# Low-part weight splitting collected on VectorE, with single weight semaphores and a later up-projection split

A Trainium2 kernel in raw Bass, reviewed for correctness before it was run.

## The reference

~~~python
import numpy as np
import jax
import jax.numpy as jnp
def _softmax(x, axis=-1):
    return jax.nn.softmax(x, axis=axis)
def _gelu(x):
    return jax.nn.gelu(x, approximate=True)
def _silu(x):
    return jax.nn.silu(x)
def _sigmoid(x):
    return jax.nn.sigmoid(x)
def _layernorm(x, axis=-1, eps=1e-05):
    m = jnp.mean(x, axis=axis, keepdims=True)
    v = jnp.var(x, axis=axis, keepdims=True)
    return (x - m) / jnp.sqrt(v + eps)
def _scatter_add(tgt, idx, src, axis=0):
    return tgt.at[idx].add(src)
def _segment_sum(src, seg, n):
    return jax.ops.segment_sum(src, seg, n)
kernel_name = 'mk_cond_seq_d2_seqx_r2_ed7e4c'
def setup_inputs(seed: int=0):
    np.random.seed(seed)
    _w = jnp.asarray
    def _rec_inputs():
        import jax
        import jax.numpy as jnp
        _rk = jax.random.key(seed)
        x = -1.528e-05 + 0.9999 * jax.random.normal(jax.random.fold_in(_rk, 1), (128, 128, 1024), jnp.float32)
        _lenS = 128 - jax.random.randint(jax.random.fold_in(_rk, 7), (128,), 0, max(1, 128 // 4) + 1, jnp.int32)
        _lenS2 = 128 - jax.random.randint(jax.random.fold_in(_rk, 8), (128,), 0, max(1, 128 // 4) + 1, jnp.int32)
        itok_B_1_2 = jax.random.randint(jax.random.fold_in(_rk, 11), (128,), 1, 3, jnp.int32)
        return (x, itok_B_1_2)
    x, itok_B_1_2 = _rec_inputs()
    def _L0_cond_setup():
        import jax, jax.numpy as jnp
        import numpy as np
        H = 1024
        K = 512
        R = 3
        B = 8
        S = 1024
        LN_EPS = 1e-05
        key = jax.random.key(seed)
        ks = jax.random.split(key, 8)
        sd_d = 1.0 / np.sqrt(H)
        sd_u = 1.0 / np.sqrt(K)
        return {'role': jax.random.randint(ks[0], (B,), 0, R), 'hidden_states': jax.random.normal(ks[1], (B, S, H), dtype=jnp.float32), 'W_down': jax.random.uniform(ks[2], (R, H, K), jnp.float32, -sd_d, sd_d), 'b_down': jax.random.uniform(ks[3], (R, K), jnp.float32, -sd_d, sd_d), 'W_up': jax.random.uniform(ks[4], (R, K, H), jnp.float32, -sd_u, sd_u), 'b_up': jax.random.uniform(ks[5], (R, H), jnp.float32, -sd_u, sd_u), 'gamma': jnp.ones((R, H), jnp.float32), 'beta': jnp.zeros((R, H), jnp.float32)}
    _L0_cond_all = _L0_cond_setup()
    _L0_cond_in = {k: v for k, v in _L0_cond_all.items() if k in ('W_down', 'b_down', 'W_up', 'b_up', 'gamma', 'beta')}
    del _L0_cond_all
    def _L1_cond_setup():
        import jax, jax.numpy as jnp
        import numpy as np
        B, S, H = (8, 1024, 1024)
        BN = 512
        E = 3
        LN_EPS = 1e-05
        key = jax.random.key(seed)
        ks = jax.random.split(key, 8)
        stream = jax.random.randint(ks[0], (B,), 0, E, dtype=jnp.int32)
        hidden_states = jax.random.normal(ks[1], (B, S, H), dtype=jnp.float32)
        W_down = jax.random.normal(ks[2], (E, H, BN), dtype=jnp.float32) * 0.02
        b_down = jnp.zeros((E, BN), dtype=jnp.float32)
        W_up = jax.random.normal(ks[3], (E, BN, H), dtype=jnp.float32) * 0.02
        b_up = jnp.zeros((E, H), dtype=jnp.float32)
        ln_w = jnp.ones((E, H), dtype=jnp.float32)
        ln_b = jnp.zeros((E, H), dtype=jnp.float32)
        return {'stream': stream, 'hidden_states': hidden_states, 'W_down': W_down, 'b_down': b_down, 'W_up': W_up, 'b_up': b_up, 'ln_w': ln_w, 'ln_b': ln_b}
    _L1_cond_all = _L1_cond_setup()
    _L1_cond_in = {k: v for k, v in _L1_cond_all.items() if k in ('W_down', 'b_down', 'W_up', 'b_up', 'ln_w', 'ln_b')}
    del _L1_cond_all
    return {'x': x, 'itok_B_1_2': itok_B_1_2, 'L0_cond_W_down': _L0_cond_in['W_down'], 'L0_cond_b_down': _L0_cond_in['b_down'], 'L0_cond_W_up': _L0_cond_in['W_up'], 'L0_cond_b_up': _L0_cond_in['b_up'], 'L0_cond_gamma': _L0_cond_in['gamma'], 'L0_cond_beta': _L0_cond_in['beta'], 'L1_cond_W_down': _L1_cond_in['W_down'], 'L1_cond_b_down': _L1_cond_in['b_down'], 'L1_cond_W_up': _L1_cond_in['W_up'], 'L1_cond_b_up': _L1_cond_in['b_up'], 'L1_cond_ln_w': _L1_cond_in['ln_w'], 'L1_cond_ln_b': _L1_cond_in['ln_b']}
def reference(x, itok_B_1_2, L0_cond_W_down, L0_cond_b_down, L0_cond_W_up, L0_cond_b_up, L0_cond_gamma, L0_cond_beta, L1_cond_W_down, L1_cond_b_down, L1_cond_W_up, L1_cond_b_up, L1_cond_ln_w, L1_cond_ln_b):
    import jax
    import jax.numpy as jnp
    def _L0_cond_ref(role, hidden_states, W_down, b_down, W_up, b_up, gamma, beta):
        import jax, jax.numpy as jnp
        import numpy as np
        H = 1024
        K = 512
        R = 3
        B = 8
        S = 1024
        LN_EPS = 1e-05
        h = jnp.einsum('bsh,bhk->bsk', hidden_states, W_down[role]) + b_down[role][:, None, :]
        h = jax.nn.gelu(h, approximate=False)
        u = jnp.einsum('bsk,bkh->bsh', h, W_up[role]) + b_up[role][:, None, :]
        y = hidden_states + u
        mean = jnp.mean(y, axis=-1, keepdims=True)
        var = jnp.mean(jnp.square(y - mean), axis=-1, keepdims=True)
        yn = (y - mean) * jax.lax.rsqrt(var + LN_EPS)
        return yn * gamma[role][:, None, :] + beta[role][:, None, :]
    def _L1_cond_ref(stream, hidden_states, W_down, b_down, W_up, b_up, ln_w, ln_b):
        import jax, jax.numpy as jnp
        import numpy as np
        B, S, H = (8, 1024, 1024)
        BN = 512
        E = 3
        LN_EPS = 1e-05
        Wd = W_down[stream]
        bd = b_down[stream]
        Wu = W_up[stream]
        bu = b_up[stream]
        g = ln_w[stream]
        b = ln_b[stream]
        residual = hidden_states
        h = jnp.einsum('bsh,bhk->bsk', hidden_states, Wd) + bd[:, None, :]
        h = jax.nn.gelu(h, approximate=False)
        h = jnp.einsum('bsk,bkh->bsh', h, Wu) + bu[:, None, :]
        h = residual + h
        mean = jnp.mean(h, axis=-1, keepdims=True)
        var = jnp.mean(jnp.square(h - mean), axis=-1, keepdims=True)
        h = (h - mean) * jax.lax.rsqrt(var + LN_EPS)
        return h * g[:, None, :] + b[:, None, :]
    x = _L0_cond_ref(itok_B_1_2, x, L0_cond_W_down, L0_cond_b_down, L0_cond_W_up, L0_cond_b_up, L0_cond_gamma, L0_cond_beta)
    x = _L1_cond_ref(itok_B_1_2, x, L1_cond_W_down, L1_cond_b_down, L1_cond_W_up, L1_cond_b_up, L1_cond_ln_w, L1_cond_ln_b)
    return x
_drawn_inputs = setup_inputs
def setup_inputs(seed=0):
    import zlib
    import numpy as np
    out = dict(_drawn_inputs(seed))
    spreads = {'L0_cond_gamma': (1.0, 0.2),
     'L0_cond_beta': (0.0, 0.1),
     'L1_cond_b_down': (0.0, 0.308),
     'L1_cond_b_up': (0.0, 0.1),
     'L1_cond_ln_w': (1.0, 0.2),
     'L1_cond_ln_b': (0.0, 0.1)}
    factors = {'L0_cond_b_down': 8.0}
    for name, (base, spread) in spreads.items():
        noise = np.random.default_rng([zlib.crc32(name.encode()), seed]).standard_normal(out[name].shape)
        drawn = base * np.exp(spread * noise) if base else spread * noise
        out[name] = jnp.asarray(drawn.astype(out[name].dtype))
    for name, factor in factors.items():
        out[name] = (out[name] * factor).astype(out[name].dtype)
    return out
~~~

## The kernel before

This version passed the check below.

~~~python
import concourse.bass as bass
import numpy as np
from concourse import mybir
from contextlib import ExitStack
NB = 128
H = 1024
K = 512
NU = 2 * NB
XB = 4
QB = 4
OB = 2
EPS = 1e-5
class Unit:
    def __init__(self, c, j=None, m=4):
        self.c, self.j, self.m = c, j, m
    def __add__(self, d):
        return Unit(self.c + d, self.j, self.m)
    def exists(self):
        return self.j is not None or 0 <= self.c < NU
    def value(self):
        return self.c if self.j is None else self.j * self.m + self.c
    def slot(self, n):
        return self.c % n
    def lap(self, n):
        k = self.c // n + 1
        return 16 * k if self.j is None else self.j * (16 * self.m // n) + 16 * k
def routed_adapters(nc, x, itok, Wd, bd, Wu, bu, ga, be, out):
    fp32 = mybir.dt.float32
    fp32r = mybir.dt.float32r
    i32 = mybir.dt.int32
    ALU = mybir.AluOpType
    ACT = mybir.ActivationFunctionType
    ctx = ExitStack()
    with ctx:
        def sb(name, shape, dt=fp32):
            return ctx.enter_context(nc.sbuf_tensor(name, shape, dt))
        def pb(name, shape):
            return ctx.enter_context(nc.psum_tensor(name, shape, fp32))
        def sem(name):
            return ctx.enter_context(nc.semaphore(name))
        wdh = sb("wdh", [128, 8, K], fp32r)
        wdl = sb("wdl", [128, 8, K], fp32r)
        wuh = sb("wuh", [128, 4, H], fp32r)
        wul = sb("wul", [128, 4, H], fp32r)
        rwd = sb("rwd", [128, 8, K])
        rwu = sb("rwu", [128, 4, H])
        rbd = sb("rbd", [128, K])
        rbu = sb("rbu", [128, H])
        rgb = sb("rgb", [128, 2, H])
        cbd = sb("cbd", [128, K])
        cbu = sb("cbu", [128, H])
        cgb = sb("cgb", [128, 2, H])
        xt = sb("xt", [128, XB, H])
        xq = sb("xq", [128, QB, 4, 256])
        xh = sb("xh", [128, 2, H], fp32r)
        xl = sb("xl", [128, 2, H], fp32r)
        hb = sb("hb", [128, K])
        hg = sb("hg", [128, 2, K])
        hq = sb("hq", [128, 2, 4, 128])
        hh = sb("hh", [128, K], fp32r)
        hl = sb("hl", [128, K], fp32r)
        y = sb("y", [128, H])
        ot = sb("ot", [128, OB, H])
        ysum = sb("ysum", [128, 2])
        nmean = sb("nmean", [128, 2])
        ssq = sb("ssq", [128, 2])
        var = sb("var", [128, 2])
        rstd = sb("rstd", [128, 2])
        mhalf = sb("mhalf", [128, 1])
        htok = nc.dram_tensor("htok", [2, 128, K], fp32).ap()
        heps = sb("heps", [128, 1])
        ones = sb("ones", [128, 1])
        rooth = sb("rooth", [128, 1])
        it = sb("it", [128, NB + 1], i32)
        io = sb("io", [128, NB + 1], i32)
        rf, tf, kf = (ot[:, 0, (NB + 1) * n:(NB + 1) * (n + 1)] for n in range(3))
        less, oneh = (ot[:, 1, NB * n:NB * (n + 1)] for n in range(2))
        jf = sb("jf", [128, 1])
        pos = sb("pos", [128, 1])
        c_ord = sb("c_ord", [1, NU], i32)
        c_q = sb("c_q", [1, NU], i32)
        c_new = sb("c_new", [1, NU], i32)
        pD = pb("pD", [128, K])
        pU = pb("pU", [128, H])
        sq = pb("sq", [128, H])
        xT = pb("xT", [128, H])
        hT = pb("hT", [128, K])
        pC = hT
        s_it = sem("s_it")
        s_io = sem("s_io")
        s_id = sem("s_id")
        s_p = sem("s_p")
        s_oh = sem("s_oh")
        s_pc = sem("s_pc")
        s_ctl = sem("s_ctl")
        s_rd = [sem(f"s_rd{g}") for g in range(2)]
        s_ru = [sem(f"s_ru{g}") for g in range(2)]
        s_rbd = sem("s_rbd")
        s_rbu = sem("s_rbu")
        s_rgb = sem("s_rgb")
        f_wd = [sem(f"f_wd{n}") for n in range(2)]
        f_wu = [sem(f"f_wu{n}") for n in range(2)]
        f_bd = sem("f_bd")
        f_gb = sem("f_gb")
        f_bu = sem("f_bu")
        s_wdh = sem("s_wdh")
        s_wd = [sem(f"s_wd{n}") for n in range(2)]
        s_wu = [sem(f"s_wu{n}") for n in range(2)]
        s_wuh = sem("s_wuh")
        s_x = [sem(f"s_x{k}") for k in range(XB)]
        s_st = [sem(f"s_st{k}") for k in range(OB)]
        s_r = sem("s_r")
        s_cb = sem("s_cb")
        s_xq = [sem(f"s_xq{k}") for k in range(QB)]
        s_T = sem("s_T")
        s_D = sem("s_D")
        s_U = sem("s_U")
        s_hs = [sem(f"s_hs{k}") for k in range(2)]
        s_hq = [sem(f"s_hq{k}") for k in range(2)]
        s_H = sem("s_H")
        s_xh = sem("s_xh")
        s_xl = sem("s_xl")
        s_hb = sem("s_hb")
        s_hg = sem("s_hg")
        s_hh = sem("s_hh")
        s_hl = sem("s_hl")
        s_y = sem("s_y")
        s_nm = sem("s_nm")
        s_sq = sem("s_sq")
        s_var = sem("s_var")
        s_rs = sem("s_rs")
        s_n = sem("s_n")
        s_o = sem("s_o")
        s_cd = sem("s_cd")
        s_cg = sem("s_cg")
        def done(eng, s, u):
            if u.exists():
                eng.wait_ge(s, u.value() + 1)
        def quarter(eng, s, u, g):
            n = 2 * u.c + g % 2 + 1
            eng.wait_ge(s[g // 2], n if u.j is None else u.j * (2 * u.m) + n)
        def up_part(g):
            return slice(2 * (g % 2), 2 * (g % 2) + 2), slice(K * (g // 2), K * (g // 2) + K)
        def steps(eng, body):
            for c in range(4):
                body(Unit(c))
            with eng.Fori(0, NU // 4 - 2) as j:
                for m in range(4):
                    body(Unit(4 + m, j))
            for c in range(NU - 4, NU + 2):
                body(Unit(c))
        def new_phase(eng, u):
            return eng.value_load(c_new[0:1, bass.ds(u.value(), 1)], min_val=0, max_val=1)
        class Phases:
            def __init__(self, eng, name):
                self.eng = eng
                self.reg = eng.alloc_register(name)
                eng.reg_mov(self.reg, 0)
            def next(self):
                before = self.eng.snap(self.reg)
                self.eng.reg_add(self.reg, self.reg, 1)
                return before
        def low_wd(eng, u, c, n):
            done(eng, s_D, u + -1)
            for g in (2 * n, 2 * n + 1):
                eng.wait_ge(s_wdh, c * 4 + (g + 1))
                s = slice(2 * g, 2 * g + 2)
                eng.tensor_tensor(wdl[:, s, :], rwd[:, s, :], wdh[:, s, :].bitcast(fp32), ALU.subtract)\
                   .then_inc(s_wd[n], 1)
            quarter(eng, s_wd, u, 2 * n + 1)
            eng.sem_inc(f_wd[n], 1)
        def low_wu(eng, u, c, n):
            done(eng, s_U, u + -1)
            for g in (2 * n, 2 * n + 1):
                kk, nn = up_part(g)
                eng.wait_ge(s_wuh, c * 4 + (g + 1))
                eng.tensor_tensor(wul[:, kk, nn], rwu[:, kk, nn], wuh[:, kk, nn].bitcast(fp32), ALU.subtract)\
                   .then_inc(s_wu[n], 1)
            quarter(eng, s_wu, u, 2 * n + 1)
            eng.sem_inc(f_wu[n], 1)
        block = ctx.enter_context(nc.Block())
        @block.sync
        def _(eng):
            eng.dma_start(it[:, 0:NB], itok.rearrange("(a n) -> a n", a=1).broadcast_to([128, NB])).then_inc(s_it, 16)
            eng.dma_start(it[:, NB:NB + 1], itok.rearrange("(n a) -> n a", a=1)).then_inc(s_it, 16)
            eng.wait_ge(s_ctl, 1)
            pd = Phases(eng, "sp_pd")
            pu = Phases(eng, "sp_pu")
            def load_down(u):
                q = eng.value_load(c_q[0:1, bass.ds(u.value(), 1)], min_val=0, max_val=5)
                c = pd.next()
                row = bass.ds(q, 1)
                eng.wait_ge(f_bd, c + 1)
                eng.dma_start(rbd[:, :], bd[row, :].broadcast_to([128, K])).then_inc(s_rbd, 16)
                for n in range(2):
                    eng.wait_ge(f_wd[n], c + 1)
                for g in range(2):
                    for a in range(4):
                        eng.dma_start(rwd[32 * a:32 * a + 32, 4 * g:4 * g + 4, :],
                                      Wd[row, 256 * a + 128 * g:256 * a + 128 * g + 128, :]
                                      .rearrange("a (k i) n -> (a i) k n", i=32)).then_inc(s_rd[g], 16)
                eng.wait_ge(f_bu, c + 1)
                eng.dma_start(rbu[:, :], bu[row, :].broadcast_to([128, H])).then_inc(s_rbu, 16)
            def load_up(u):
                q = eng.value_load(c_q[0:1, bass.ds(u.value(), 1)], min_val=0, max_val=5)
                c = pu.next()
                row = bass.ds(q, 1)
                for n in range(2):
                    eng.wait_ge(f_wu[n], c + 1)
                for g in range(2):
                    for a in range(4):
                        eng.dma_start(rwu[32 * a:32 * a + 32, 2 * g:2 * g + 2, :],
                                      Wu[row, 128 * a + 64 * g:128 * a + 64 * g + 64, :]
                                      .rearrange("a (k i) n -> (a i) k n", i=32)).then_inc(s_ru[g], 16)
                eng.wait_ge(f_gb, c + 1)
                eng.dma_start(rgb[:, 0, :], ga[row, :].broadcast_to([128, H])).then_inc(s_rgb, 16)
                eng.dma_start(rgb[:, 1, :], be[row, :].broadcast_to([128, H])).then_inc(s_rgb, 16)
            def load_q(u, src):
                o = eng.value_load(c_ord[0:1, bass.ds(u.value(), 1)], min_val=0, max_val=NB - 1)
                k = u.slot(QB)
                done(eng, s_T, u + -QB)
                for a in range(4):
                    eng.dma_start(xq[32 * a:32 * a + 32, k, :, :],
                                  src[bass.ds(o, 1), :, 256 * a:256 * a + 256]
                                  .rearrange("a (b j) n -> (a j) b n", j=32)).then_inc(s_xq[k], 16)
            def load_t(u, src):
                o = eng.value_load(c_ord[0:1, bass.ds(u.value(), 1)], min_val=0, max_val=NB - 1)
                k = u.slot(XB)
                done(eng, s_y, u + -XB)
                eng.dma_start(xt[:, k, :], src[bass.ds(o, 1), :, :].rearrange("a p n -> (a p) n"))\
                   .then_inc(s_x[k], 16)
            def maybe_up(u):
                if u.j is None and u.c == 0:
                    load_up(u)
                elif u.exists():
                    with eng.If(new_phase(eng, u) == 1):
                        load_up(u)
            def load(u, src, before):
                t = u + -2
                load_q(u, src)
                if t.exists():
                    load_t(t, before)
                if u.j is None and u.c == 0:
                    load_down(u)
                else:
                    with eng.If(new_phase(eng, u) == 1):
                        load_down(u)
                maybe_up(u + -2)
            for c in range(8):
                load(Unit(c), x, x)
            with eng.Fori(0, NB // 4 - 2) as j:
                for m in range(4):
                    load(Unit(8 + m, j), x, x)
            for c in range(NB, NB + 4):
                eng.wait_ge(s_st[c % OB], Unit(c - NB).lap(OB))
                load(Unit(c), out, x if c < NB + 2 else out)
            with eng.Fori(0, NB // 4 - 1) as j:
                for m in range(4):
                    eng.wait_ge(s_st[m % OB], Unit(4 + m, j).lap(OB))
                    load(Unit(NB + 4 + m, j), out, out)
            for c in range(NU - 2, NU):
                load_t(Unit(c), out)
                maybe_up(Unit(c))
        @block.gpsimd
        def _(eng):
            eng.iota(io[:, 0:NB], pattern=[[1, NB]], base=0, channel_multiplier=0).then_inc(s_io, 1)
            eng.iota(io[:, NB:NB + 1], pattern=[[1, 1]], base=0, channel_multiplier=1).then_inc(s_io, 1)
            eng.memset(mhalf[:, :], -0.5).then_inc(s_id, 1)
            eng.memset(heps[:, :], H * EPS).then_inc(s_id, 1)
            eng.memset(ones[:, :], 1.0).then_inc(s_id, 1)
            eng.memset(rooth[:, :], float(H) ** 0.5).then_inc(s_id, 1)
            eng.wait_ge(s_id, 4)
            for s in (f_bu, f_wd[1], f_wu[1], f_gb):
                eng.sem_inc(s, 1)
            eng.wait_ge(s_ctl, 1)
            phases = Phases(eng, "pl_ph")
            pd = Phases(eng, "pl_pd")
            pg = Phases(eng, "pl_pg")
            pu = Phases(eng, "pl_pu")
            def low(u, ph, part, s):
                if u.j is None and u.c == 0:
                    part(eng, u, ph.next(), 1)
                elif u.exists():
                    new = new_phase(eng, u)
                    with eng.If(new == 1):
                        part(eng, u, ph.next(), 1)
                    with eng.If(new == 0):
                        eng.sem_inc(s[1], 2)
            def take_bu(u, c):
                done(eng, s_r, u + -1)
                eng.wait_ge(s_rbu, c * 16 + 16)
                eng.tensor_tensor(cbu[:, :], rbu[:, :], ones[:, 0:1].broadcast_to([128, H]), ALU.mult).then_inc(f_bu, 1)
            def take_gb(p):
                if p.exists():
                    if p.j is None and p.c == 0:
                        copy_gb(p, pg.next())
                    else:
                        with eng.If(new_phase(eng, p) == 1):
                            copy_gb(p, pg.next())
                    eng.drain().then_inc(s_cg, 1)
            def copy_gb(p, c):
                done(eng, s_o, p + -1)
                eng.wait_ge(s_rgb, c * 32 + 32)
                eng.tensor_tensor(cgb[:, 0, :], rgb[:, 0, :], rooth[:, 0:1].broadcast_to([128, H]), ALU.mult)
                eng.tensor_tensor(cgb[:, 1, :], rgb[:, 1, :], ones[:, 0:1].broadcast_to([128, H]), ALU.mult)\
                   .then_inc(f_gb, 1)
            def residual(u):
                if u.j is None and u.c == 0:
                    take_bu(u, phases.next())
                else:
                    with eng.If(new_phase(eng, u) == 1):
                        take_bu(u, phases.next())
                eng.drain().then_inc(s_cb, 1)
                done(eng, s_cb, u)
                eng.wait_ge(s_x[u.slot(XB)], u.lap(XB))
                done(eng, s_hb, u)
                eng.tensor_tensor(xt[:, u.slot(XB), :], xt[:, u.slot(XB), :], cbu[:, :], ALU.add).then_inc(s_r, 1)
            def body(i):
                if i.j is None and i.c == 0:
                    low(i, pd, low_wd, s_wd)
                if i.exists():
                    residual(i)
                low(i + -1, pu, low_wu, s_wu)
                if i.j is not None or i.c + 1 < NU:
                    low(i + 1, pd, low_wd, s_wd)
                v = i + -2
                if v.exists():
                    k = v.slot(2)
                    done(eng, s_sq, v)
                    eng.tensor_tensor(var[:, k:k + 1], ssq[:, k:k + 1], heps[:, :], ALU.add).then_inc(s_var, 1)
                    done(eng, s_var, v)
                    eng.tensor_tensor(rstd[:, k:k + 1], var[:, k:k + 1], mhalf[:, :], ALU.pow).then_inc(s_rs, 1)
                take_gb(i + -1)
            steps(eng, body)
        @block.tensor
        def _(eng):
            eng.wait_ge(s_oh, 2)
            eng.matmul(pC[0:1, 0:NB], jf[:, :], oneh[:, :], start=True, stop=True)
            eng.matmul(pC[0:1, NB:NU], rf[:, NB:NB + 1], oneh[:, :], start=True, stop=True).then_inc(s_pc, 1)
            def body(i):
                if i.exists():
                    done(eng, s_xh, i)
                    done(eng, s_xl, i)
                    done(eng, s_hb, i + -1)
                    n = 0
                    b = i.slot(2)
                    for k in range(8):
                        if k % 2 == 0:
                            quarter(eng, s_wd, i, k // 2)
                        for a, w in ((xh, wdh), (xh, wdl), (xl, wdh)):
                            last = eng.matmul(pD[:, :], a[:, b, 128 * k:128 * k + 128], w[:, k, :],
                                              start=(n == 0), stop=(n == 23))
                            n += 1
                    last.then_inc(s_D, 1)
                v = i + -2
                if v.exists():
                    done(eng, s_hh, v)
                    done(eng, s_hl, v)
                    done(eng, s_y, v + -1)
                    for m in range(2):
                        n = 0
                        for k in range(4):
                            if k % 2 == 0:
                                quarter(eng, s_wu, v, 2 * m + k // 2)
                            for a, w in ((hh, wuh), (hh, wul), (hl, wuh)):
                                last = eng.matmul(pU[:, K * m:K * m + K], a[:, 128 * k:128 * k + 128],
                                                  w[:, k, K * m:K * m + K], start=(n == 0), stop=(n == 11))
                                n += 1
                    last.then_inc(s_U, 1)
            steps(eng, body)
        @block.scalar
        def _(eng):
            eng.wait_ge(s_ctl, 1)
            pd = Phases(eng, "ac_pd")
            pu = Phases(eng, "ac_pu")
            def take_wd(i):
                c = pd.next()
                done(eng, s_D, i + -1)
                for g in range(4):
                    eng.wait_ge(s_rd[g // 2], c * 64 + 64)
                    eng.activation(wdh[:, 2 * g:2 * g + 2, :], rwd[:, 2 * g:2 * g + 2, :], ACT.Copy)\
                       .then_inc(s_wdh, 1)
            def take_wu(i):
                c = pu.next()
                done(eng, s_U, i + -1)
                for g in range(4):
                    kk, nn = up_part(g)
                    eng.wait_ge(s_ru[g % 2], c * 64 + 64)
                    eng.activation(wuh[:, kk, nn], rwu[:, kk, nn], ACT.Copy).then_inc(s_wuh, 1)
            def split_x(u):
                done(eng, s_T, u)
                done(eng, s_D, u + -2)
                eng.activation(xh[:, u.slot(2), :], xT[:, :], ACT.Copy).then_inc(s_xh, 1)
                if u.j is None and u.c == 0:
                    take_wd(u)
                else:
                    with eng.If(new_phase(eng, u) == 1):
                        take_wd(u)
            def split_h(p):
                done(eng, s_H, p)
                done(eng, s_U, p + -1)
                eng.activation(hh[:, :], hT[:, :], ACT.Copy)\
                   .then_inc(s_hh, 1)
                if p.j is None and p.c == 0:
                    take_wu(p)
                else:
                    with eng.If(new_phase(eng, p) == 1):
                        take_wu(p)
            def body(i):
                if i.j is None and i.c == 0:
                    split_x(i)
                if i.j is not None or i.c + 1 < NU:
                    split_x(i + 1)
                h = i.slot(2)
                if i.exists():
                    done(eng, s_hb, i)
                    if (i + -2).exists():
                        eng.wait_ge(s_hs[h], (i + -2).lap(2))
                    eng.activation(hg[:, h, :], hb[:, :], ACT.Gelu).then_inc(s_hg, 1)
                    if (i + -2).exists():
                        eng.wait_ge(s_hq[h], (i + -2).lap(2) * 4)
                    done(eng, s_hg, i)
                    eng.dma_start(htok[h, :, :], hg[:, h, :]).then_inc(s_hs[h], 16)
                p = i + -1
                if p.exists():
                    split_h(p)
                v = i + -2
                if v.exists():
                    k = v.slot(2)
                    done(eng, s_nm, v)
                    done(eng, s_rs, v + -2)
                    eng.activation(sq[:, :], y[:, :], ACT.Square, bias=nmean[:, k:k + 1],
                                   accum_out=ssq[:, k:k + 1]).then_inc(s_sq, 1)
                if i.exists():
                    eng.wait_ge(s_hs[h], i.lap(2))
                    done(eng, s_H, i + -2)
                    for a in range(4):
                        eng.dma_start(hq[32 * a:32 * a + 32, h, :, :],
                                      htok[h, :, 128 * a:128 * a + 128].rearrange("(b j) n -> j b n", j=32))\
                           .then_inc(s_hq[h], 16)
                w = i + -3
                if w.exists():
                    store(w)
                if i.j is None and i.c == NU + 1:
                    store(i + -2)
            def store(w):
                o = eng.value_load(c_ord[0:1, bass.ds(w.value(), 1)], min_val=0, max_val=NB - 1)
                done(eng, s_o, w)
                eng.dma_start(out[bass.ds(o, 1), :, :].rearrange("a p n -> (a p) n"), ot[:, w.slot(OB), :])\
                   .then_inc(s_st[w.slot(OB)], 16)
            steps(eng, body)
            for k in range(OB):
                eng.wait_ge(s_st[k], 16 * NU // OB)
        @block.vector
        def _(eng):
            chain = [0]
            def link(ins):
                chain[0] += 1
                ins.then_inc(s_p, 1)
                eng.wait_ge(s_p, chain[0])
            eng.wait_ge(s_it, 32)
            eng.wait_ge(s_io, 2)
            eng.tensor_copy(jf[:, :], io[:, NB:NB + 1]).then_inc(s_oh, 1)
            link(eng.tensor_scalar(tf[:, :], it[:, :], 0.0, 3.0, ALU.is_lt, ALU.mult))
            link(eng.tensor_tensor(tf[:, :], tf[:, :], it[:, :], ALU.add))
            link(eng.tensor_scalar(rf[:, :], tf[:, :], 0.0, 2.0, ALU.max, ALU.min))
            link(eng.scalar_tensor_tensor(out=kf[:, :], in0=rf[:, :], scalar=float(NB), in1=io[:, :],
                                          op0=ALU.mult, op1=ALU.add))
            link(eng.tensor_scalar(less[:, :], kf[:, 0:NB], kf[:, NB:NB + 1], None, ALU.is_lt))
            link(eng.reduce_sum(pos[:, :], less[:, :], mybir.AxisListType.X))
            eng.tensor_scalar(oneh[:, :], io[:, 0:NB], pos[:, 0:1], None, ALU.is_equal).then_inc(s_oh, 1)
            eng.wait_ge(s_pc, 1)
            eng.tensor_copy(c_ord[:, 0:NB], pC[0:1, 0:NB])
            eng.tensor_copy(c_ord[:, NB:NU], pC[0:1, 0:NB])
            eng.tensor_copy(c_q[:, 0:NB], pC[0:1, NB:NU])
            eng.memset(c_new[:, 0:1], 1)
            link(eng.tensor_scalar(c_q[:, NB:NU], pC[0:1, NB:NU], 3.0, None, ALU.add))
            eng.tensor_tensor(c_new[:, 1:NU], c_q[:, 1:NU], c_q[:, 0:NU - 1], ALU.not_equal).then_inc(s_ctl, 1)
            for s in (f_wd[0], f_wu[0], f_bd):
                eng.sem_inc(s, 1)
            eng.wait_ge(s_ctl, 1)
            pd = Phases(eng, "ve_pd")
            pu = Phases(eng, "ve_pu")
            def take_down(i):
                c = pd.next()
                done(eng, s_hb, i + -1)
                eng.wait_ge(s_rbd, c * 16 + 16)
                eng.tensor_copy(cbd[:, :], rbd[:, :]).then_inc(f_bd, 1)
                low_wd(eng, i, c, 0)
            def transpose_x(u):
                k = u.slot(QB)
                eng.wait_ge(s_xq[k], u.lap(QB) * 4)
                done(eng, s_xl, u + -1)
                eng.transpose(xT[:, :].rearrange("p (k b j) -> p k b j", b=4, j=32), xq[:, k, :, :].rearrange("p b (k i) -> p k b i", i=32)).then_inc(s_T, 1)
            def split_x(u):
                done(eng, s_xh, u)
                done(eng, s_D, u + -2)
                k = u.slot(2)
                eng.tensor_tensor(xl[:, k, :], xT[:, :],
                                  xh[:, k, :].bitcast(fp32), ALU.subtract).then_inc(s_xl, 1)
                if u.j is None and u.c == 0:
                    take_down(u)
                else:
                    new = new_phase(eng, u)
                    with eng.If(new == 1):
                        take_down(u)
                    with eng.If(new == 0):
                        eng.sem_inc(s_wd[0], 2)
            def body(i):
                if i.j is None and i.c == 0:
                    transpose_x(i)
                    split_x(i)
                    transpose_x(i + 1)
                if i.exists():
                    done(eng, s_D, i)
                    if i.j is None and i.c == 0:
                        eng.wait_ge(f_bd, 2)
                    done(eng, s_T, i + 1) if i.j is not None or i.c + 1 < NU else None
                    done(eng, s_hg, i + -1)
                    eng.tensor_tensor(hb[:, :], pD[:, :], cbd[:, :], ALU.add).then_inc(s_hb, 1)
                if i.j is not None or i.c + 1 < NU:
                    split_x(i + 1)
                p = i + -1
                v = i + -2
                k = v.slot(2)
                if p.exists():
                    h = p.slot(2)
                    eng.wait_ge(s_hq[h], p.lap(2) * 4)
                    done(eng, s_hl, p + -1)
                    eng.transpose(hT[:, :].rearrange("p (k b j) -> p k b j", b=4, j=32), hq[:, h, :, :].rearrange("p b (k i) -> p k b i", i=32))\
                       .then_inc(s_H, 1)
                if i.j is not None or i.c + 2 < NU:
                    transpose_x(i + 2)
                if v.exists():
                    done(eng, s_U, v)
                    done(eng, s_r, v)
                    eng.scalar_tensor_tensor(out=y[:, :], in0=pU[:, :], scalar=1.0, in1=xt[:, v.slot(XB), :],
                                             op0=ALU.mult, op1=ALU.add, accum_out=ysum[:, k:k + 1]).then_inc(s_y, 1)
                    done(eng, s_y, v)
                    eng.tensor_scalar(nmean[:, k:k + 1], ysum[:, k:k + 1], -1.0 / H, None, ALU.mult)\
                       .then_inc(s_nm, 1)
                if p.exists():
                    done(eng, s_hh, p)
                    eng.tensor_tensor(hl[:, :], hT[:, :],
                                      hh[:, :].bitcast(fp32), ALU.subtract).then_inc(s_hl, 1)
                    if p.j is None and p.c == 0:
                        new = None
                        low_wu(eng, p, pu.next(), 0)
                    else:
                        new = new_phase(eng, p)
                        with eng.If(new == 1):
                            low_wu(eng, p, pu.next(), 0)
                        with eng.If(new == 0):
                            eng.sem_inc(s_wu[0], 2)
                if v.exists():
                    o = v.slot(OB)
                    if (v + -OB).exists():
                        eng.wait_ge(s_st[o], (v + -OB).lap(OB))
                    done(eng, s_nm, v)
                    done(eng, s_cg, v)
                    eng.scalar_tensor_tensor(out=ot[:, o, :], in0=y[:, :], scalar=nmean[:, k:k + 1],
                                             in1=cgb[:, 0, :], op0=ALU.add, op1=ALU.mult).then_inc(s_n, 1)
                    done(eng, s_rs, v)
                    done(eng, s_n, v)
                    eng.scalar_tensor_tensor(out=ot[:, o, :], in0=ot[:, o, :], scalar=rstd[:, k:k + 1],
                                             in1=cgb[:, 1, :], op0=ALU.mult, op1=ALU.add).then_inc(s_o, 1)
            steps(eng, body)
_OUT = ((NB, 128, H), "float32")
def kernel(x, itok_B_1_2, L0_cond_W_down, L0_cond_b_down, L0_cond_W_up, L0_cond_b_up, L0_cond_gamma, L0_cond_beta,
           L1_cond_W_down, L1_cond_b_down, L1_cond_W_up, L1_cond_b_up, L1_cond_ln_w, L1_cond_ln_b):
    import concourse.bacc as bacc
    from concourse.bass_utils import run_bass_kernel_spmd
    given = {
        "x": x,
        "itok": itok_B_1_2,
        "Wd": np.concatenate([L0_cond_W_down, L1_cond_W_down]),
        "bd": np.concatenate([L0_cond_b_down, L1_cond_b_down]),
        "Wu": np.concatenate([L0_cond_W_up, L1_cond_W_up]),
        "bu": np.concatenate([L0_cond_b_up, L1_cond_b_up]),
        "ga": np.concatenate([L0_cond_gamma, L1_cond_ln_w]),
        "be": np.concatenate([L0_cond_beta, L1_cond_ln_b]),
    }
    nc = bacc.Bacc("TRN2", target_bir_lowering=False, num_devices=1)
    arrays, args = {}, []
    for name, a in given.items():
        a = np.ascontiguousarray(a)
        arrays[f"in_{name}"] = a
        args.append(nc.dram_tensor(f"in_{name}", a.shape, mybir.dt.from_np(a.dtype), kind="ExternalInput").ap())
    out = nc.dram_tensor("out_0", _OUT[0], mybir.dt.from_np(np.dtype(_OUT[1])), kind="ExternalOutput").ap()
    routed_adapters(nc, *args, out)
    r = run_bass_kernel_spmd(nc, [arrays], core_ids=[0])
    return r.results[0]["out_0"]
~~~

## The change

The residual (low) parts of the down and up weights were computed half on VectorE and half on GpSimd, each half with its own semaphores. This version computes all four quarters on VectorE and uses one counter each for `s_wd`, `s_wu`, `f_wd` and `f_wu`, so GpSimd keeps only the bias, gain and variance work. The up-weight split also moves later in each trip: on ScalarE after the `Square` pass, and on VectorE between the two normalisation steps. The statistics of the older unit are then no longer held up behind the next unit's up-weight split.

~~~diff
--- before.py
+++ after.py
@@ -97,16 +97,16 @@
         s_ru = [sem(f"s_ru{g}") for g in range(2)]
         s_rbd = sem("s_rbd")
         s_rbu = sem("s_rbu")
         s_rgb = sem("s_rgb")
-        f_wd = [sem(f"f_wd{n}") for n in range(2)]
-        f_wu = [sem(f"f_wu{n}") for n in range(2)]
+        f_wd = sem("f_wd")
+        f_wu = sem("f_wu")
         f_bd = sem("f_bd")
         f_gb = sem("f_gb")
         f_bu = sem("f_bu")
         s_wdh = sem("s_wdh")
-        s_wd = [sem(f"s_wd{n}") for n in range(2)]
-        s_wu = [sem(f"s_wu{n}") for n in range(2)]
+        s_wd = sem("s_wd")
+        s_wu = sem("s_wu")
         s_wuh = sem("s_wuh")
         s_x = [sem(f"s_x{k}") for k in range(XB)]
         s_st = [sem(f"s_st{k}") for k in range(OB)]
         s_r = sem("s_r")
@@ -136,10 +136,9 @@
         def done(eng, s, u):
             if u.exists():
                 eng.wait_ge(s, u.value() + 1)
         def quarter(eng, s, u, g):
-            n = 2 * u.c + g % 2 + 1
-            eng.wait_ge(s[g // 2], n if u.j is None else u.j * (2 * u.m) + n)
+            eng.wait_ge(s, 4 * u.c + g + 1 if u.j is None else u.j * (4 * u.m) + (4 * u.c + g + 1))
         def up_part(g):
             return slice(2 * (g % 2), 2 * (g % 2) + 2), slice(K * (g // 2), K * (g // 2) + K)
         def steps(eng, body):
             for c in range(4):
@@ -159,26 +158,8 @@
             def next(self):
                 before = self.eng.snap(self.reg)
                 self.eng.reg_add(self.reg, self.reg, 1)
                 return before
-        def low_wd(eng, u, c, n):
-            done(eng, s_D, u + -1)
-            for g in (2 * n, 2 * n + 1):
-                eng.wait_ge(s_wdh, c * 4 + (g + 1))
-                s = slice(2 * g, 2 * g + 2)
-                eng.tensor_tensor(wdl[:, s, :], rwd[:, s, :], wdh[:, s, :].bitcast(fp32), ALU.subtract)\
-                   .then_inc(s_wd[n], 1)
-            quarter(eng, s_wd, u, 2 * n + 1)
-            eng.sem_inc(f_wd[n], 1)
-        def low_wu(eng, u, c, n):
-            done(eng, s_U, u + -1)
-            for g in (2 * n, 2 * n + 1):
-                kk, nn = up_part(g)
-                eng.wait_ge(s_wuh, c * 4 + (g + 1))
-                eng.tensor_tensor(wul[:, kk, nn], rwu[:, kk, nn], wuh[:, kk, nn].bitcast(fp32), ALU.subtract)\
-                   .then_inc(s_wu[n], 1)
-            quarter(eng, s_wu, u, 2 * n + 1)
-            eng.sem_inc(f_wu[n], 1)
         block = ctx.enter_context(nc.Block())
         @block.sync
         def _(eng):
             eng.dma_start(it[:, 0:NB], itok.rearrange("(a n) -> a n", a=1).broadcast_to([128, NB])).then_inc(s_it, 16)
@@ -191,10 +172,9 @@
                 c = pd.next()
                 row = bass.ds(q, 1)
                 eng.wait_ge(f_bd, c + 1)
                 eng.dma_start(rbd[:, :], bd[row, :].broadcast_to([128, K])).then_inc(s_rbd, 16)
-                for n in range(2):
-                    eng.wait_ge(f_wd[n], c + 1)
+                eng.wait_ge(f_wd, c + 1)
                 for g in range(2):
                     for a in range(4):
                         eng.dma_start(rwd[32 * a:32 * a + 32, 4 * g:4 * g + 4, :],
                                       Wd[row, 256 * a + 128 * g:256 * a + 128 * g + 128, :]
@@ -204,10 +184,9 @@
             def load_up(u):
                 q = eng.value_load(c_q[0:1, bass.ds(u.value(), 1)], min_val=0, max_val=5)
                 c = pu.next()
                 row = bass.ds(q, 1)
-                for n in range(2):
-                    eng.wait_ge(f_wu[n], c + 1)
+                eng.wait_ge(f_wu, c + 1)
                 for g in range(2):
                     for a in range(4):
                         eng.dma_start(rwu[32 * a:32 * a + 32, 2 * g:2 * g + 2, :],
                                       Wu[row, 128 * a + 64 * g:128 * a + 64 * g + 64, :]
@@ -269,28 +248,13 @@
             eng.memset(heps[:, :], H * EPS).then_inc(s_id, 1)
             eng.memset(ones[:, :], 1.0).then_inc(s_id, 1)
             eng.memset(rooth[:, :], float(H) ** 0.5).then_inc(s_id, 1)
             eng.wait_ge(s_id, 4)
-            for s in (f_bu, f_wd[1], f_wu[1], f_gb):
+            for s in (f_bu, f_gb):
                 eng.sem_inc(s, 1)
             eng.wait_ge(s_ctl, 1)
             phases = Phases(eng, "pl_ph")
-            pd = Phases(eng, "pl_pd")
             pg = Phases(eng, "pl_pg")
-            pu = Phases(eng, "pl_pu")
-            def low(u, ph, part, s):
-                if u.j is None and u.c == 0:
-                    part(eng, u, ph.next(), 1)
-                elif u.exists():
-                    new = new_phase(eng, u)
-                    with eng.If(new == 1):
-                        part(eng, u, ph.next(), 1)
-                    with eng.If(new == 0):
-                        eng.sem_inc(s[1], 2)
-            def take_bu(u, c):
-                done(eng, s_r, u + -1)
-                eng.wait_ge(s_rbu, c * 16 + 16)
-                eng.tensor_tensor(cbu[:, :], rbu[:, :], ones[:, 0:1].broadcast_to([128, H]), ALU.mult).then_inc(f_bu, 1)
             def take_gb(p):
                 if p.exists():
                     if p.j is None and p.c == 0:
                         copy_gb(p, pg.next())
@@ -303,8 +267,12 @@
                 eng.wait_ge(s_rgb, c * 32 + 32)
                 eng.tensor_tensor(cgb[:, 0, :], rgb[:, 0, :], rooth[:, 0:1].broadcast_to([128, H]), ALU.mult)
                 eng.tensor_tensor(cgb[:, 1, :], rgb[:, 1, :], ones[:, 0:1].broadcast_to([128, H]), ALU.mult)\
                    .then_inc(f_gb, 1)
+            def take_bu(u, c):
+                done(eng, s_r, u + -1)
+                eng.wait_ge(s_rbu, c * 16 + 16)
+                eng.tensor_tensor(cbu[:, :], rbu[:, :], ones[:, 0:1].broadcast_to([128, H]), ALU.mult).then_inc(f_bu, 1)
             def residual(u):
                 if u.j is None and u.c == 0:
                     take_bu(u, phases.next())
                 else:
@@ -315,15 +283,10 @@
                 eng.wait_ge(s_x[u.slot(XB)], u.lap(XB))
                 done(eng, s_hb, u)
                 eng.tensor_tensor(xt[:, u.slot(XB), :], xt[:, u.slot(XB), :], cbu[:, :], ALU.add).then_inc(s_r, 1)
             def body(i):
-                if i.j is None and i.c == 0:
-                    low(i, pd, low_wd, s_wd)
                 if i.exists():
                     residual(i)
-                low(i + -1, pu, low_wu, s_wu)
-                if i.j is not None or i.c + 1 < NU:
-                    low(i + 1, pd, low_wd, s_wd)
                 v = i + -2
                 if v.exists():
                     k = v.slot(2)
                     done(eng, s_sq, v)
@@ -400,13 +363,8 @@
                 done(eng, s_H, p)
                 done(eng, s_U, p + -1)
                 eng.activation(hh[:, :], hT[:, :], ACT.Copy)\
                    .then_inc(s_hh, 1)
-                if p.j is None and p.c == 0:
-                    take_wu(p)
-                else:
-                    with eng.If(new_phase(eng, p) == 1):
-                        take_wu(p)
             def body(i):
                 if i.j is None and i.c == 0:
                     split_x(i)
                 if i.j is not None or i.c + 1 < NU:
@@ -430,8 +388,13 @@
                     done(eng, s_nm, v)
                     done(eng, s_rs, v + -2)
                     eng.activation(sq[:, :], y[:, :], ACT.Square, bias=nmean[:, k:k + 1],
                                    accum_out=ssq[:, k:k + 1]).then_inc(s_sq, 1)
+                if p.j is None and p.c == 0:
+                    take_wu(p)
+                elif p.exists():
+                    with eng.If(new_phase(eng, p) == 1):
+                        take_wu(p)
                 if i.exists():
                     eng.wait_ge(s_hs[h], i.lap(2))
                     done(eng, s_H, i + -2)
                     for a in range(4):
@@ -475,19 +438,36 @@
             eng.tensor_copy(c_q[:, 0:NB], pC[0:1, NB:NU])
             eng.memset(c_new[:, 0:1], 1)
             link(eng.tensor_scalar(c_q[:, NB:NU], pC[0:1, NB:NU], 3.0, None, ALU.add))
             eng.tensor_tensor(c_new[:, 1:NU], c_q[:, 1:NU], c_q[:, 0:NU - 1], ALU.not_equal).then_inc(s_ctl, 1)
-            for s in (f_wd[0], f_wu[0], f_bd):
+            for s in (f_wd, f_wu, f_bd):
                 eng.sem_inc(s, 1)
             eng.wait_ge(s_ctl, 1)
             pd = Phases(eng, "ve_pd")
             pu = Phases(eng, "ve_pu")
-            def take_down(i):
+            def take_wd(i):
                 c = pd.next()
+                done(eng, s_D, i + -1)
+                for g in range(4):
+                    eng.wait_ge(s_wdh, c * 4 + (g + 1))
+                    s = slice(2 * g, 2 * g + 2)
+                    eng.tensor_tensor(wdl[:, s, :], rwd[:, s, :], wdh[:, s, :].bitcast(fp32), ALU.subtract)\
+                       .then_inc(s_wd, 1)
                 done(eng, s_hb, i + -1)
                 eng.wait_ge(s_rbd, c * 16 + 16)
                 eng.tensor_copy(cbd[:, :], rbd[:, :]).then_inc(f_bd, 1)
-                low_wd(eng, i, c, 0)
+                quarter(eng, s_wd, i, 3)
+                eng.sem_inc(f_wd, 1)
+            def take_wu(i):
+                c = pu.next()
+                done(eng, s_U, i + -1)
+                for g in range(4):
+                    eng.wait_ge(s_wuh, c * 4 + (g + 1))
+                    kk, nn = up_part(g)
+                    eng.tensor_tensor(wul[:, kk, nn], rwu[:, kk, nn], wuh[:, kk, nn].bitcast(fp32), ALU.subtract)\
+                       .then_inc(s_wu, 1)
+                quarter(eng, s_wu, i, 3)
+                eng.sem_inc(f_wu, 1)
             def transpose_x(u):
                 k = u.slot(QB)
                 eng.wait_ge(s_xq[k], u.lap(QB) * 4)
                 done(eng, s_xl, u + -1)
@@ -498,15 +478,15 @@
                 k = u.slot(2)
                 eng.tensor_tensor(xl[:, k, :], xT[:, :],
                                   xh[:, k, :].bitcast(fp32), ALU.subtract).then_inc(s_xl, 1)
                 if u.j is None and u.c == 0:
-                    take_down(u)
+                    take_wd(u)
                 else:
                     new = new_phase(eng, u)
                     with eng.If(new == 1):
-                        take_down(u)
+                        take_wd(u)
                     with eng.If(new == 0):
-                        eng.sem_inc(s_wd[0], 2)
+                        eng.sem_inc(s_wd, 4)
             def body(i):
                 if i.j is None and i.c == 0:
                     transpose_x(i)
                     split_x(i)
@@ -542,25 +522,27 @@
                 if p.exists():
                     done(eng, s_hh, p)
                     eng.tensor_tensor(hl[:, :], hT[:, :],
                                       hh[:, :].bitcast(fp32), ALU.subtract).then_inc(s_hl, 1)
-                    if p.j is None and p.c == 0:
-                        new = None
-                        low_wu(eng, p, pu.next(), 0)
-                    else:
-                        new = new_phase(eng, p)
-                        with eng.If(new == 1):
-                            low_wu(eng, p, pu.next(), 0)
-                        with eng.If(new == 0):
-                            eng.sem_inc(s_wu[0], 2)
                 if v.exists():
                     o = v.slot(OB)
                     if (v + -OB).exists():
                         eng.wait_ge(s_st[o], (v + -OB).lap(OB))
                     done(eng, s_nm, v)
                     done(eng, s_cg, v)
                     eng.scalar_tensor_tensor(out=ot[:, o, :], in0=y[:, :], scalar=nmean[:, k:k + 1],
                                              in1=cgb[:, 0, :], op0=ALU.add, op1=ALU.mult).then_inc(s_n, 1)
+                if p.exists():
+                    if p.j is None and p.c == 0:
+                        take_wu(p)
+                    else:
+                        new = new_phase(eng, p)
+                        with eng.If(new == 1):
+                            take_wu(p)
+                        with eng.If(new == 0):
+                            eng.sem_inc(s_wu, 4)
+                if v.exists():
+                    o = v.slot(OB)
                     done(eng, s_rs, v)
                     done(eng, s_n, v)
                     eng.scalar_tensor_tensor(out=ot[:, o, :], in0=ot[:, o, :], scalar=rstd[:, k:k + 1],
                                              in1=cgb[:, 1, :], op0=ALU.mult, op1=ALU.add).then_inc(s_o, 1)
~~~

## The check

The check is the build for the chip, then a run in the instruction-level simulator with its race detector on. The run must end, and the outputs must be finite and agree with the reference within bounds. The ways it can end:

A. it passes
B. a data race: two accesses to the same memory (SBUF, PSUM or DRAM) that nothing orders, a PSUM bank conflict among them
C. a semaphore race: a wait that different increments can meet, or an increment or clear that is not ordered with a wait and can change what the wait sees
D. deadlock or hang: instructions wait on each other for ever, whether the build finds the cycle, the simulator stops, or the run times out
E. NaN or inf turns up in an output or on the way
F. wrong values: finite, but they differ from the reference by more than the check allows
G. a read of memory that was never written or still holds another tile's data, or an access out of bounds
H. the build refuses the kernel: no space, an operand or instruction that the hardware rules do not allow, or a check of the builder such as low-precision accumulation
I. the chip stops the program with an error

## The review, before the run

**Counts on the merged semaphores.** Each unit adds four to `s_wd`: four `tensor_tensor(...).then_inc(s_wd, 1)` in a new phase, otherwise `eng.sem_inc(s_wd, 4)`. `quarter` waits for `4 * u.c + g + 1`, or `u.j * (4 * u.m)` plus that inside the loop. Unit 4+m at trip j has value 4j+4+m, and four times that is 16j+4(4+m), so the forms agree. Unit 255 ends at 1024. `s_wu` has the same form, over p = 0..255 in bodies 1..256.

**Wait met by a later unit.** VectorE reaches the `s_wd` increments of unit i+1 only after `done(eng, s_D, i)` in the same body. All of TensorE's `s_wd` waits for unit i are past by then. The `s_wu` increments of p follow y(p-1), which waits `s_U` of p-1. Both are safe.

**Raw weight reuse.** `f_wd` starts at 1 and gains one after `quarter(eng, s_wd, i, 3)`, so all VectorE reads of `rwd` are complete. The ScalarE reads are complete too, through the four `s_wdh` waits. SP waits `f_wd >= c + 1` before reloading. `f_wu`, `rwu` and `s_wuh` follow the same scheme. No list index of the old semaphores remains.

**wdl, wul, wdh, wuh against TensorE.** Writers wait `s_D` or `s_U` of the previous unit. Readers wait for the quarter. `up_part(g)` with g = 2m + k//2 gives exactly the slices that TensorE reads.

**cbd, the least trusted place.** The copy into `cbd` now follows the four subtractions, so the closing `s_wd` wait no longer covers it. Its reader is the `hb` add of the next body.
- Unit 0 has `eng.wait_ge(f_bd, 2)`.
- Other units wait `done(eng, s_T, i + 1)`. That transpose is issued on VectorE after the copy, and VectorE is strict FIFO by the Trainium skill (PSUM page), so its completion covers the copy.
- Unit 255 lacks the `s_T` wait, but VectorE's own `s_y` and `s_nm` waits lie in between.
- The passing version already relies on in-order completion in the `c_ord`/`c_q` setup.
- The copy's overwrite of `cbd` is held by `done(eng, s_hb, i + -1)`.

**Deadlock at a new phase.** In body i, VectorE blocks in `take_wu(p)` for `s_wuh`.
- ScalarE reaches its `take_wu(p)` after hh(p) and `Square` of v. These need `s_H` of p, `s_U` and `s_nm` of v, all produced earlier in VectorE's body or by TensorE, and `s_rs` of v-2 from an earlier GpSimd body.
- The weights need SP's load of unit i+1, which waits `s_T` of i-3 and `s_y` of i-5, plus flags of the previous phase.
- The first normalisation step needs `s_cg` of v from GpSimd body i-1 and the store of v-2, issued in ScalarE body i-1.
- The last step needs `s_rs` of v, and GpSimd gets `s_sq` before ScalarE starts `take_wu`. No cycle appears.

**Split normalisation.** `ot[:, o, :]` is stored only after `s_o`. The second step still waits `s_n` and `s_rs`. `cgb` is replaced only after `s_o` of the unit before. `y` is overwritten only after `s_rs` of the older unit, which implies `s_sq`.

**GpSimd without the split.** Its remaining work waits explicitly on `s_r`, `s_rbu`, `s_cb`, `s_x`, `s_hb`, `s_sq`, `s_var`, `s_o` and `s_rgb`. Nothing borrowed order from the removed waits.

**PSUM.** All eight banks keep their owners. The moved work touches SBUF only, and `hT`, `xT`, `pD` and `pU` keep their handshakes.

**Edges and numerics.** Body 1 takes p = 0 statically, and bodies 0 and 257 skip p. The arithmetic is unchanged, as are shapes and space. There are four fewer semaphores.

A 0.91, B 0.03, C 0.02, D 0.02, E 0.002, F 0.008, G 0.002, H 0.007, I 0.001

Forecast: A

## The result

The version passed the check.

## Why

The run passed, so no fault shows. The orders below are read from the code; no run with one of them removed is shown.

**One counter instead of two.** Every unit must add exactly four to `s_wd` and four to `s_wu`. A new phase does so with four subtractions, and any other unit with `eng.sem_inc(s_wd, 4)` or `eng.sem_inc(s_wu, 4)`. TensorE waits for `4 * u.c + g + 1`, which for unit 1 is 5, 6, 7 and 8. Had the old amount of 2 stayed, a unit 1 in the same phase as unit 0 would leave the counter at 6. TensorE would then wait for 7, and VectorE would wait for `s_D` of unit 1 without end (not run).

**The closing wait.** `quarter(eng, s_wd, i, 3)` stands before `eng.sem_inc(f_wd, 1)`. A bare semaphore increment is sequencer work, and the Trainium skill (PSUM page) states that such an increment can fire while earlier engine work is in flight. Without the wait, `f_wd` could rise while the subtractions still read `rwd`, and SP's reload would then rest on its `f_bd` wait, met by the `cbd` copy issued after them (not run). The same wait puts the four increments of a new phase before the next unit's `sem_inc(s_wd, 4)`.

**cbd.** The copy now follows the subtractions, so the closing wait no longer covers it. For most units the next `hb` add waits for `done(eng, s_T, i + 1)`, and that transpose is issued on VectorE after the copy. Unit 0 also has `eng.wait_ge(f_bd, 2)`. The last unit, were it a new phase, rests on the `s_y` and `s_nm` waits of the body before. Apart from the `f_bd` wait, which counts the copy's own increment, this leans on VectorE completing in order. The earlier passing version leans on that too, for `c_ord`, whose copies carry no increment of their own.

**The later up split.** ScalarE comes to `done(eng, s_nm, v)`, then `Square`, then `take_wu(p)`. VectorE issues the `nmean` step before its own `take_wu(p)`, where it waits for `s_wuh`. The `s_nm` that ScalarE needs there is therefore issued before VectorE can block on `s_wuh` of p. Had VectorE's `take_wu` been placed above the `y` and `nmean` block, it would have waited for `s_wuh` while ScalarE stood earlier at `s_nm`, and neither would have moved (not run). GpSimd adds no cycle: it posts `s_rs` for v ahead of `take_gb(i + -1)`, the part that waits for VectorE's `s_o`.

**Split normalisation.** The second step still waits for `s_rs` and `s_n`, the store waits for `s_o`, and `cgb` is replaced only after the previous unit's `s_o`. The next `y` is therefore written only after `s_rs`, which follows the `Square` that reads the old `y`.

**What stays open.** The inputs draw roles 1 and 2 only, so there are at most two phases per layer. Three roles were not run. Phase changes on neighbouring units would need a role drawn exactly once, and the draw is not printed. Nothing shows which single wait is needed, nor whether the new order is faster.

## On a chip

The simulator pass leaves open whether VectorE's data lands in the order that the `cbd` copy relies on. The Trainium skill (VectorE page) reports stale same-engine reads on trn2 between consecutive operations, and says that a semaphore or one intervening operation removes them. In this code later VectorE operations, and waits on their semaphores, lie between the copy and its reader (for unit 0 also a wait on the copy's own increment), but no chip run is shown.

## The review in hindsight

The forecast of A was right. Three steps decided it: equating the static and in-loop forms of `quarter` at four per unit, finding that the moved `cbd` copy had lost the cover of the closing `s_wd` wait and then finding what replaces it, and placing `Square` ahead of ScalarE's `take_wu` and `nmean` ahead of VectorE's.

The review gave `cbd` the least trust. It backed the in-order argument with a place where the passing version already depends on the same thing, which is stronger than the argument alone.

One thing was left thin. For the last unit it says only that the `s_y` and `s_nm` waits "lie in between", without counting out that `take_wd` for unit 255 is issued in body 254, ahead of those waits, and its reader is in body 255. The conclusion holds.

## What to carry to other kernels

When semaphores are merged, recount every increment on every branch, the skipped-work branch included, and compare the static and in-loop wait formulas on real units. When an instruction moves behind the ones that a closing wait counts, list what that wait used to cover and find the line that covers it now. When a blocking step moves on two engines, put both in code order and check that each engine has issued what the other needs before it blocks.
